# Re-timing of TensorE's side work (fold, turn, tile rows, query products, token and key turns) around the score and sum stream in the attention phase

A Trainium2 kernel in raw Bass, reviewed for correctness before it was run.

## The reference

~~~python
import numpy as np
import jax
import jax.numpy as jnp
def _softmax(x, axis=-1):
    return jax.nn.softmax(x, axis=axis)
def _gelu(x):
    return jax.nn.gelu(x, approximate=True)
def _silu(x):
    return jax.nn.silu(x)
def _sigmoid(x):
    return jax.nn.sigmoid(x)
def _layernorm(x, axis=-1, eps=1e-05):
    m = jnp.mean(x, axis=axis, keepdims=True)
    v = jnp.var(x, axis=axis, keepdims=True)
    return (x - m) / jnp.sqrt(v + eps)
def _scatter_add(tgt, idx, src, axis=0):
    return tgt.at[idx].add(src)
def _segment_sum(src, seg, n):
    return jax.ops.segment_sum(src, seg, n)
kernel_name = 'mk_lm_tower_d1_tok_ids1024_r4_c0cdb6'
def setup_inputs(seed: int=0):
    np.random.seed(seed)
    _w = jnp.asarray
    def _rec_inputs():
        import jax
        import jax.numpy as jnp
        _rk = jax.random.key(seed)
        x = jax.random.randint(jax.random.fold_in(_rk, 1), (4, 1024), 0, 12564, jnp.int32)
        return x
    x = _rec_inputs()
    def _L0_tok_setup():
        import jax, jax.numpy as jnp
        import numpy as np
        VOCAB = 50257
        D_MODEL = 256
        N_BASES = 4
        B, S = (8, 2048)
        key = jax.random.key(seed)
        k1, k2, k3, k4 = jax.random.split(key, 4)
        x = jax.random.randint(k1, (B, S), 0, VOCAB, dtype=jnp.int32).astype(jnp.int64)
        coeff_weight = jax.random.normal(k2, (VOCAB, N_BASES), dtype=jnp.float32)
        base_embed_weight = jax.random.normal(k3, (N_BASES, D_MODEL), dtype=jnp.float32)
        lang_bias = jax.random.normal(k4, (N_BASES, D_MODEL), dtype=jnp.float32)
        return {'x': x, 'lang_id': 2, 'coeff_weight': coeff_weight, 'base_embed_weight': base_embed_weight, 'lang_bias': lang_bias}
    _L0_tok_all = _L0_tok_setup()
    _L0_tok_in = {k: v for k, v in _L0_tok_all.items() if k in ('coeff_weight', 'base_embed_weight', 'lang_bias')}
    del _L0_tok_all
    def _L0_attn_setup():
        import jax, jax.numpy as jnp
        import numpy as np
        import math
        B, S, D, H = (4, 512, 256, 16)
        DK = D // H
        key = jax.random.key(seed)
        ks = jax.random.split(key, 5)
        scale = 1.0 / math.sqrt(D)
        return {'x': jax.random.normal(ks[0], (B, S, D), dtype=jnp.float32), 'Wv': jax.random.normal(ks[1], (D, D), dtype=jnp.float32) * scale, 'bv': jax.random.normal(ks[2], (D,), dtype=jnp.float32) * scale, 'Wo': jax.random.normal(ks[3], (D, D), dtype=jnp.float32) * scale, 'bo': jax.random.normal(ks[4], (D,), dtype=jnp.float32) * scale}
    _L0_attn_all = _L0_attn_setup()
    _L0_attn_in = {k: v for k, v in _L0_attn_all.items() if k in ('Wv', 'bv', 'Wo', 'bo')}
    del _L0_attn_all
    def _L0_ffn_setup():
        import jax, jax.numpy as jnp
        import numpy as np
        NUM_EXPERTS = 8
        TOP_K = 2
        MOE_DIM = 512
        def _moe_forward(x, moe_router, moe_w13, moe_w2):
            b, s, d = x.shape
            x_flat = x.reshape(b * s, d)
            router_logits = jnp.einsum('td,de->te', x_flat, moe_router)
            topk_logits, topk_idx = jax.lax.top_k(router_logits, TOP_K)
            topk_weights = jax.nn.softmax(topk_logits, axis=-1).astype(x.dtype)
            tokens = x_flat.shape[0]
            expert_ids = topk_idx.reshape(tokens * TOP_K)
            dispatch_weights = topk_weights.reshape(tokens * TOP_K)
            sort_idx = jnp.argsort(expert_ids, axis=0)
            token_ids = jnp.arange(tokens * TOP_K, dtype=jnp.int32) // TOP_K
            token_ids_sort = token_ids[sort_idx]
            x_sort = x_flat[token_ids_sort]
            w_sort = dispatch_weights[sort_idx].astype(x_flat.dtype)
            group_sizes = jnp.bincount(expert_ids, length=NUM_EXPERTS).astype(jnp.int32)
            w13_out = jax.lax.ragged_dot(x_sort, moe_w13, group_sizes)
            gate, up = jnp.split(w13_out, [MOE_DIM], axis=-1)
            hidden = jax.nn.silu(gate) * up
            out_dispatch = jax.lax.ragged_dot(hidden, moe_w2, group_sizes)
            out_flat = jnp.zeros_like(x_flat).at[token_ids_sort].add(out_dispatch * w_sort[:, None], mode='drop')
            return out_flat.reshape(b, s, d)
        key = jax.random.key(seed)
        k1, k2, k3, k4 = jax.random.split(key, 4)
        B, S, D = (4, 512, 256)
        x = jax.random.normal(k1, (B, S, D), dtype=jnp.float32)
        moe_router = jax.random.normal(k2, (D, NUM_EXPERTS), dtype=jnp.float32) * 0.02
        moe_w13 = jax.random.normal(k3, (NUM_EXPERTS, D, 2 * MOE_DIM), dtype=jnp.float32) * 0.02
        moe_w2 = jax.random.normal(k4, (NUM_EXPERTS, MOE_DIM, D), dtype=jnp.float32) * 0.02
        return {'x': x, 'moe_router': moe_router, 'moe_w13': moe_w13, 'moe_w2': moe_w2}
    _L0_ffn_all = _L0_ffn_setup()
    _L0_ffn_in = {k: v for k, v in _L0_ffn_all.items() if k in ('moe_router', 'moe_w13', 'moe_w2')}
    del _L0_ffn_all
    return {'x': x, 'L0_tok_coeff_weight': _L0_tok_in['coeff_weight'], 'L0_tok_base_embed_weight': _L0_tok_in['base_embed_weight'], 'L0_tok_lang_bias': _L0_tok_in['lang_bias'], 'L0_attn_Wv': _L0_attn_in['Wv'], 'L0_attn_bv': _L0_attn_in['bv'], 'L0_attn_Wo': _L0_attn_in['Wo'], 'L0_attn_bo': _L0_attn_in['bo'], 'L0_ffn_moe_router': _L0_ffn_in['moe_router'], 'L0_ffn_moe_w13': _L0_ffn_in['moe_w13'], 'L0_ffn_moe_w2': _L0_ffn_in['moe_w2']}
def reference(x, L0_tok_coeff_weight, L0_tok_base_embed_weight, L0_tok_lang_bias, L0_attn_Wv, L0_attn_bv, L0_attn_Wo, L0_attn_bo, L0_ffn_moe_router, L0_ffn_moe_w13, L0_ffn_moe_w2):
    import jax
    import jax.numpy as jnp
    def _L0_tok_ref(x, lang_id, coeff_weight, base_embed_weight, lang_bias):
        import jax, jax.numpy as jnp
        import numpy as np
        VOCAB = 50257
        D_MODEL = 256
        N_BASES = 4
        B, S = (8, 2048)
        coeff = jax.nn.softmax(coeff_weight[x], axis=-1)
        bases = base_embed_weight + lang_bias
        scale = jnp.sqrt(jnp.asarray(bases.shape[1], dtype=bases.dtype))
        out = jnp.einsum('bsn,nd->bsd', coeff, bases) * scale
        out = out + lang_bias[lang_id] * 0.1
        return out
    def _L0_attn_ref(x, Wv, bv, Wo, bo):
        import jax, jax.numpy as jnp
        import numpy as np
        import math
        B, S, D, H = (4, 512, 256, 16)
        DK = D // H
        b, s, d = x.shape
        h, dk = (H, DK)
        p = jnp.einsum('bsd,ed->bse', x, Wv) + bv
        p = p.reshape(b, s, h, dk).transpose(0, 2, 1, 3)
        q = k = v = p
        scores = jnp.einsum('bhqd,bhkd->bhqk', q, k) / math.sqrt(dk)
        attn = jax.nn.softmax(scores, axis=-1)
        out = jnp.einsum('bhqk,bhkd->bhqd', attn, v)
        out = out.reshape(b, s, h * dk)
        return jnp.einsum('bsd,ed->bse', out, Wo) + bo
    def _L0_ffn_ref(x, moe_router, moe_w13, moe_w2):
        import jax, jax.numpy as jnp
        import numpy as np
        NUM_EXPERTS = 8
        TOP_K = 2
        MOE_DIM = 512
        def _moe_forward(x, moe_router, moe_w13, moe_w2):
            b, s, d = x.shape
            x_flat = x.reshape(b * s, d)
            router_logits = jnp.einsum('td,de->te', x_flat, moe_router)
            topk_logits, topk_idx = jax.lax.top_k(router_logits, TOP_K)
            topk_weights = jax.nn.softmax(topk_logits, axis=-1).astype(x.dtype)
            tokens = x_flat.shape[0]
            expert_ids = topk_idx.reshape(tokens * TOP_K)
            dispatch_weights = topk_weights.reshape(tokens * TOP_K)
            sort_idx = jnp.argsort(expert_ids, axis=0)
            token_ids = jnp.arange(tokens * TOP_K, dtype=jnp.int32) // TOP_K
            token_ids_sort = token_ids[sort_idx]
            x_sort = x_flat[token_ids_sort]
            w_sort = dispatch_weights[sort_idx].astype(x_flat.dtype)
            group_sizes = jnp.bincount(expert_ids, length=NUM_EXPERTS).astype(jnp.int32)
            w13_out = jax.lax.ragged_dot(x_sort, moe_w13, group_sizes)
            gate, up = jnp.split(w13_out, [MOE_DIM], axis=-1)
            hidden = jax.nn.silu(gate) * up
            out_dispatch = jax.lax.ragged_dot(hidden, moe_w2, group_sizes)
            out_flat = jnp.zeros_like(x_flat).at[token_ids_sort].add(out_dispatch * w_sort[:, None], mode='drop')
            return out_flat.reshape(b, s, d)
        return _moe_forward(x, moe_router, moe_w13, moe_w2)
    h = _L0_tok_ref(x, 2, L0_tok_coeff_weight, L0_tok_base_embed_weight, L0_tok_lang_bias)
    h = h + _L0_attn_ref(_layernorm(h, axis=-1), L0_attn_Wv, L0_attn_bv, L0_attn_Wo, L0_attn_bo)
    h = h + _L0_ffn_ref(_layernorm(h, axis=-1), L0_ffn_moe_router, L0_ffn_moe_w13, L0_ffn_moe_w2)
    return h
_drawn_inputs = setup_inputs
def setup_inputs(seed=0):
    import zlib
    import numpy as np
    out = dict(_drawn_inputs(seed))
    spreads = {}
    factors = {'L0_attn_bv': 8.0,
     'L0_attn_bo': 8.0,
     'L0_ffn_moe_router': 8.0,
     'L0_ffn_moe_w13': 8.0,
     'L0_ffn_moe_w2': 8.0}
    for name, (base, spread) in spreads.items():
        noise = np.random.default_rng([zlib.crc32(name.encode()), seed]).standard_normal(out[name].shape)
        drawn = base * np.exp(spread * noise) if base else spread * noise
        out[name] = jnp.asarray(drawn.astype(out[name].dtype))
    for name, factor in factors.items():
        out[name] = (out[name] * factor).astype(out[name].dtype)
    return out
~~~

## The kernel before

This version passed the check below.

Parts that the change does not touch are left out, as marked.

~~~python
import math
from contextlib import ExitStack
import concourse.bass as bass
from concourse import mybir
F32 = mybir.dt.float32
BF16 = mybir.dt.bfloat16
F16 = mybir.dt.float16
I32 = mybir.dt.int32
U32 = mybir.dt.uint32
ALU = mybir.AluOpType
ACT = mybir.ActivationFunctionType
X = mybir.AxisListType.X
ds = bass.ds
P = 128
NBATCH, S, D = 4, 1024, 256
T = NBATCH * S
NT = T // P
KT = S // P
H = 16
DK = D // H
NB = 4
NA = NB + 1
E, FF = 8, 512
PART = 32
NSPLIT = 6
HG = H // 4
XR0 = 64
XC0 = XR0 + NA
XROWS = XC0 + NB
QROWS = XROWS + NA * NA
ONE_PAIR = 0x3F803F80
NJ = D // DK
NR = S // NJ
ETILES = 2 * T // P + E
ECOLS = ETILES + 2
USUAL = ETILES - 4
SAFE = 40.0
XW = D + 2
DE = D + E
SLOTS = T // P
TROWS = 3 * P
FREE = 2
XBUF = 4
WIDE, BUFS, RING = 3, 2, 4
EARLY = 3
GROUPS = NBATCH * HG
GITEMS = 4 * 2 * KT
GQUADS = GITEMS // 4
ITEMS = GROUPS * GITEMS
UNITS = -(-ITEMS // WIDE)
EPS = 1e-5
ROOM = 11000
EXPERTS_ROOM = 7200
TINY = 1e-30
class Parts:
    pass
class Carve:
    def __init__(self, room):
        self.room, self.at = room, 0
    def __call__(self, name, shape, dt=F32):
        size = 2 if dt in (BF16, F16) else 4
        n = math.prod(shape[1:])
        words = -(-n * size // 4)
        view = self.room[0:shape[0], self.at:self.at + words]
        self.at += -(-words // 8) * 8
        assert self.at <= self.room.shape[1], (name, self.at, self.room.shape)
        if dt != F32:
            view = view.bitcast(dt)
        if n * size % 4:
            view = view[:, 0:n]
        if len(shape) > 2:
            names = "abcdef"[0:len(shape) - 1]
            view = view.rearrange(f"p ({' '.join(names)}) -> p {' '.join(names)}", **dict(zip(names[1:], shape[2:])))
        return view
class Chain:
    def __init__(self, eng, sem):
# ... lines 77 to 81 left out
def attention(g, ins, out, sem, tmp, early, late, initial):
# ... lines 83 to 94 left out
    ak_one, ak_rep = late("ak_one", [P, KT, PART], BF16), late("ak_rep", [P, KT, 4, PART], BF16)
    quad, a_res = late("quad", [P, KT, NB, NB]), late("a_res", [P, 2, KT, NA])
    tmax, csum, tvar, tseed = late("tmax", [P, KT]), late("csum", [P, KT]), late("tvar", [P, KT]), late("tseed", [P, KT], I32)
    trstd, tt = late("trstd", [P, KT]), late("tt", [P, KT])
# ... lines 99 to 113 left out
    first_rows = tmp.room[:, 0:XBUF * XW]
    assert tmp.at >= XBUF * XW
    qf = tmp("qf", [P, 2, S], BF16)
    bo_wide, m_blk = tmp("bo_wide", [P, 2, H]), tmp("m_blk", [P, 2, 2, 2, NJ, NB])
# ... lines 118 to 132 left out
    WB = 3
# ... lines 134 to 143 left out
    at_row, at_row_i = tmp("at_row", [P, 4]), tmp("at_row_i", [P, 4], I32)
    tmp.at = max(tmp.at, EXPERTS_ROOM)
    w_raw = tmp("w_raw", [P, WB, 2 * FF])
    row_hot = acc_s[:].rearrange("p (k r) -> p k r", k=4)
# ... lines 148 to 167 left out
    ACC, UB = 6, 7
    LAST = GROUPS - 1
    BC, BCT, PROD, M5T, KMOV, MMASK = range(1, 7)
    ZT, TRI, TOT = 256, 288, 288 + 2 * E
# ... lines 172 to 178 left out
    BESIDE = W13 + EARLY
    def raw(n):
        piece = w_raw[:, n % WB, :]
        return piece if n < W13 else piece.rearrange("p (c d) -> p c d", c=4)
    def pieces_of(grp):
        return range(BESIDE * grp // GROUPS, BESIDE * (grp + 1) // GROUPS)
    def unit_items(u):
        return range(WIDE * u, min(WIDE * u + WIDE, ITEMS))
    def place_of(item):
        return item // GITEMS, item % GITEMS // 8, item % 8 // 4, item % 4
    def preparing(grp, step):
        batch = grp // HG + 1
        return batch if initial and grp % HG == step and batch < NBATCH else None
    def tile_of(grp, kk):
        return KT * (grp // HG) + 2 * (grp % HG) + kk
    def sync(sp):
        out_rows = out[0:T].rearrange("(t p) d -> p t d", p=P)
# ... lines 196 to 229 left out
        def heads_of_batches():
            sp.wait_ge(heads_ready, 1)
            for b in range(1, NBATCH):
                sp.dma_start(g.xT[0:XR0, S * b:S * b + S], g.xT[0:XR0, 0:S]).then_inc(heads_in, 16)
        if initial:
            weights_and_keys()
        for grp in range(GROUPS):
            for n in pieces_of(grp):
                load(n)
            if grp == 0:
                if initial:
                    heads_of_batches()
                    sp.wait_ge(consts_ready, 1)
# ... lines 243 to 248 left out
        for n in range(BESIDE, len(pieces)):
            load(n)
        store_x(GROUPS - 2)
        store_h(GROUPS - 1)
        store_x(GROUPS - 1)
        if initial:
            sp.wait_ge(heads_in, 16 * (NBATCH - 1))
            sp.wait_ge(kr_saved, 16)
        for k in range(2):
            sp.wait_ge(h_stored[k], 16 * (GROUPS // 2))
            sp.wait_ge(x_stored[k], 16 * (GROUPS // 2))
    def tensor(pe):
        def query_product(grp, half):
            n, b, hg = 2 * grp + half, grp // HG, grp % HG
            if n >= 1:
                pe.wait_ge(u_read, n)
            if initial and half == 0 and grp == 1:
                pe.wait_ge(pair_copied, KT // 2)
            if initial and half == 0 and hg == 0:
                pe.wait_ge(krb_ready, b + 1)
                pe.wait_ge(xq_copied, b + 1)
            if half == 0 and grp >= 2:
                pe.wait_ge(h_copied, 2 * (grp - 2) + 2)
            pe.matmul(PS[:, UB, :], g.krb[:, b % 2, P * hg:P * hg + P],
                      g.xq[:, S * b + 512 * half:S * b + 512 * half + 512], start=True, stop=True).then_inc(u_mm, 1)
        def scores(u):
            if u >= BUFS:
                pe.wait_ge(exp_done, u - BUFS + 1)
            for i, item in enumerate(unit_items(u)):
                grp, kt, c, slot = place_of(item)
                if item % GITEMS in (0, 4):
                    pe.wait_ge(qf_ready, 2 * grp + 1 + c)
                if initial and item % (HG * GITEMS) == 0:
                    pe.wait_ge(ak_copied, grp // HG + 1)
                r, k0 = slice(32 * slot, 32 * slot + 32), S * (grp // HG) + P * kt
                last = pe.matmul(PS[:, WIDE * (u % BUFS) + i, :], g.ak[r, k0:k0 + P],
                                 qf[r, grp % 2, 512 * c:512 * c + 512], start=True, stop=True)
            last.then_inc(scores_ready, 1)
        def sums(quad):
            grp, kt, c, _ = place_of(4 * quad)
            if quad % GQUADS == 0 and grp >= 1:
                pe.wait_ge(acc_copied, grp)
            if initial and quad % (HG * GQUADS) == 0:
                pe.wait_ge(va_ready, grp // HG + 1)
            pe.wait_ge(exp_done, (4 * quad + 3) // WIDE + 1)
            for slot in range(4):
                last = pe.matmul(PS[32 * slot:32 * slot + 32, ACC, :], g.va[:, KT * (grp // HG) + kt, c, :],
                                 prob[:, (4 * quad + slot) % (RING * WIDE), :],
                                 start=kt == 0 and c == 0, stop=kt == KT - 1 and c == 1)
            last.then_inc(summed, 1)
        def fold(grp):
            pe.wait_ge(acc_copied, grp + 1)
            pe.wait_ge(u_read, min(2 * grp + 4, 2 * GROUPS))
            if grp >= 1:
                pe.wait_ge(rank_read, grp)
            if initial and grp == 0:
                pe.wait_ge(consts_ready, 1)
                pe.wait_ge(pair_copied, KT)
            batch = preparing(grp, 1)
            if batch is not None:
                pe.wait_ge(xT_copied, 2 * batch + 2)
            batch = preparing(grp, 2)
            if batch is not None:
                pe.wait_ge(own_read, batch + 1)
            for i in range(4):
# ... lines 314 to 316 left out
        def turn(grp):
# ... lines 318 to 321 left out
            last.then_inc(z_turned, 1)
        def tile_rows(grp, kk):
            t = tile_of(grp, kk)
            if initial and grp == 0:
                pe.wait_ge(ex_in, 16)
                pe.wait_ge(heads_ready, 1)
                pe.wait_ge(router_copied, 5)
            if initial and grp == HG:
                pe.wait_ge(heads_in, 16 * (NBATCH - 1))
            if kk == 0:
                pe.wait_ge(z_placed, grp + 1)
            else:
                pe.wait_ge(h_copied, 2 * grp + 1)
            pe.matmul(PS[:, UB, 0:DE], g.xT[0:XROWS, P * t:P * t + P], g.resid[:], start=True, stop=False)
# ... lines 336 to 351 left out
        def rank(grp):
            pe.wait_ge(chosen_ready, grp + 1)
            pe.wait_ge(u_read, min(2 * grp + 6, 2 * GROUPS))
            batch = preparing(grp + 1, 1)
            if batch is not None:
                pe.wait_ge(xT_copied, 2 * batch + 1)
            batch = preparing(grp + 1, 2)
            if batch is not None:
                pe.wait_ge(xq_copied, batch + 1)
            if initial and grp + 1 == GROUPS - HG:
                pe.wait_ge(flag_set, 1)
            pick = chosen[:].rearrange("p t e -> p (t e)")
# ... lines 364 to 419 left out
                last = pe.transpose(PS[:, 0, NB * c:NB * c + NB], bc[:, P * c:P * c + P], g.ident[0:NB, 0:NB])
            last.then_inc(pe_step, 1)
            pe.wait_ge(dve_out, BCT)
            pe.wait_ge(wv_in, 16)
            for c in range(2):
                for k in range(2):
                    last = pe.matmul(PS[:, 1, NB * c:NB * c + NB], wvT_s[:, k, P * c:P * c + P], g.bcT[:, k, :],
                                     start=k == 0, stop=k == 1)
            last.then_inc(pe_step, 1)
            pe.wait_ge(dve_out, PROD)
            for k in range(2):
                last = pe.matmul(PS[:, 3, 0:NB * NB], g.ones[:], bc_bc[:, k].rearrange("p m n -> p (m n)"),
                                 start=k == 0, stop=k == 1)
            last.then_inc(pe_step, 1)
            pe.wait_ge(dve_out, KMOV)
            for k in range(2):
                last = pe.matmul(PS[XR0:XC0, 4, :], m5T[:, k, :], kmov[:, k].rearrange("p h r -> p (h r)"),
                                 start=k == 0, stop=k == 1)
            last.then_inc(pe_step, 1)
            for k in range(2):
                last = pe.matmul(PS[0:PART, 6, :], m5_rows[:, k, :], kmov[:, k].rearrange("p h r -> p (h r)"),
                                 start=k == 0, stop=k == 1)
            last.then_inc(pe_step, 1)
            pe.wait_ge(dve_out, MMASK)
            for k in range(2):
                last = pe.matmul(PS[:, 5, 0:H * NA], mod_sel[:], mmask[:, k].rearrange("p h n -> p (h n)"),
                                 start=k == 0, stop=k == 1)
            last.then_inc(pe_step, 1)
        def worst_own():
            pe.wait_ge(all_ready, 1)
            pe.transpose(PS[0:1, UB, 0:H], all_own[:], g.ident[0:H, 0:H]).then_inc(all_mm, 1)
        def after(quad):
            grp, at = quad // GQUADS, quad % GQUADS
            if initial and grp == 0:
                if at == 0:
                    router_mean()
                if at == 1:
                    router_products()
                if at == 3:
                    bias_rows()
                    pe.wait_ge(router_copied, 5)
                if at in (4, 5, 6, 7):
                    pair_product(at - 4)
                if at in (11, 12, 13, 14):
                    pair_product(at - 7)
            if grp >= 1:
                if at == 1:
                    fold(grp - 1)
                if at == 3:
                    turn(grp - 1)
                if at in (5, 6 if grp == LAST else 7):
                    tile_rows(grp - 1, int(at > 5))
            if at in (8, 10) and grp + 1 < GROUPS:
                query_product(grp + 1, int(at == 10))
            if at == 12 and preparing(grp, 1):
                pe.wait_ge(u_read, 2 * grp + 4)
                turn_tokens(preparing(grp, 1), 0, UB)
            if at == 12 and preparing(grp, 2):
                pe.wait_ge(u_read, 2 * grp + 4)
                turn_keys(preparing(grp, 2), UB)
            if at == 12 and initial and grp == GROUPS - HG:
                pe.wait_ge(u_read, 2 * grp + 4)
                worst_own()
            if at == (10 if grp == LAST else 14) and grp >= 1:
                rank(grp - 1)
            if at == 15 and preparing(grp, 1):
                pe.wait_ge(rank_read, grp)
                turn_tokens(preparing(grp, 1), 1, UB)
            if at == 15 and preparing(grp, 2):
                pe.wait_ge(rank_read, grp)
                own_scores(preparing(grp, 2), UB)
        if initial:
            weights_and_keys()
            turn_tokens(0, 0, 0)
            turn_tokens(0, 1, 1)
            turn_keys(0, 2)
            pe.wait_ge(kq_in, 16 * NA)
            pe.wait_ge(kr_copied, 1)
            own_scores(0, 4)
        query_product(0, 0)
        query_product(0, 1)
        for u in range(BUFS - 1):
            scores(u)
        quad = 0
        for u in range(UNITS):
            if u + BUFS - 1 < UNITS:
                scores(u + BUFS - 1)
            while 4 * quad + 3 < WIDE * u and 4 * quad + 3 < ITEMS:
                sums(quad)
                after(quad)
                quad += 1
        while quad < ITEMS // 4:
            sums(quad)
            after(quad)
            quad += 1
        last_residuals()
        fold(LAST)
        turn(LAST)
        last_rows()
        rank(LAST)
        slot_table()
        pe.wait_ge(near_ready, 1)
        pe.matmul(PS[0:1, 5, 0:1], near_p[:], g.ones[:, 0:1], start=True, stop=True).then_inc(near_mm, 1)
        for n in range(12):
            pe.matmul(PS[:, 0, :], g.ones_b[:], g.ak[:, 0:512], start=True, stop=True)
    def gpsimd(pool):
        def low(n):
            pool.wait_ge(w_hi, n + 1)
            pool.tensor_tensor(pieces[n][2], raw(n), pieces[n][1], ALU.subtract).then_inc(w_lo, 1)
        def note(grp):
            pool.wait_ge(pos_ready, grp + 1)
            for k in range(2):
                for kk in range(2):
                    pool.indirect_dma_start(g.slots, bass.IndirectOffsetOnAxis(
                        pos_i[:, grp % 2, 2 * k + kk:2 * k + kk + 1].bitcast(U32), 0),
                        g.pair_no[:, tile_of(grp, kk), k:k + 1], None,
                        bounds_check=TROWS * P - 1, oob_is_err=True).then_inc(noted[grp % 2], 16)
        def gather(batch):
            for t in range(KT * batch, KT * batch + KT):
                pool.indirect_dma_start(g.cw[:, t, :], None, ins["coeff"],
                                        bass.IndirectOffsetOnAxis(g.xi[:, t:t + 1].bitcast(U32), 0)).then_inc(gathered[batch], 16)
        def values(batch):
            pool.wait_ge(xtok_ready, batch + 1)
            for c in range(2):
                last = pool.tensor_copy(g.va[:, KT * batch:KT * batch + KT, c, 8 * c:8 * c + NA], xa)
            last.then_inc(va_ready, 1)
        def constants():
            step = Chain(pool, pool_step)
            own_head = g.xT[0:H, 0:S]
            step(pool.memset(g.xT[0:XR0, 0:S], 0.0))
            step(pool.memset(own_head, 1.0))
            step(pool.affine_select(own_head, own_head, [[1, S]], ALU.is_ge, 0.0, 0, -NR))
            pool.affine_select(own_head, own_head, [[-1, S]], ALU.is_ge, 0.0, NR - 1, NR).then_inc(heads_ready, 1)
            step(pool.memset(g.fold_sel[:], 0.0))
            picks = g.fold_sel[:].rearrange("p (c s r) -> p c s r", c=2, s=4)
            step(pool.affine_select(picks, picks, [[-8, 2], [-32, 4], [-1, 8]], ALU.not_equal, 1.0, 0, 1))
            step(pool.affine_select(tri_f[:], g.ones[:], [[1, P]], ALU.is_gt, 0.0, 0, -1))
# ... lines 557 to 566 left out
            pool.sem_inc(consts_ready, 1)
        if initial:
            pool.iota(mod_i[:], [[1, P]], P, -1).then_inc(const_ready, 1)
            pool.iota(head_i[:], [[P, 2], [-DK, H]], 0, 1).then_inc(const_ready, 1)
# ... lines 571 to 580 left out
        pool.wait_ge(blank_in, 16 * (TROWS // P))
        if initial:
            pool.wait_ge(qf_ready, 1)
            pool.wait_ge(kr_saved, 16)
        for grp in range(GROUPS):
            if preparing(grp, 2) is not None:
                values(preparing(grp, 2))
            if initial and grp == GROUPS - HG:
                pool.wait_ge(krb_ready, NBATCH)
            for n in pieces_of(grp):
# ... lines 591 to 598 left out
        for k in range(2):
            pool.wait_ge(noted[k], 64 * ((GROUPS - k) // 2))
        pool.indirect_dma_start(table_s[:], None, g.table,
                                bass.IndirectOffsetOnAxis(row[:].bitcast(U32), 0),
                                bounds_check=TROWS - 1, oob_is_err=True).then_inc(table_in, 16)
        pool.wait_ge(idx_ready, 1)
        for k in range(2):
            pool.wait_ge(h_stored[k], 16 * (GROUPS // 2))
            pool.wait_ge(x_stored[k], 16 * (GROUPS // 2))
    def lows_left(pool):
        for n in range(BESIDE + WB, len(pieces)):
            pool.wait_ge(w_hi, n + 1)
            pool.tensor_tensor(pieces[n][2], raw(n), pieces[n][1], ALU.subtract).then_inc(w_lo, 1)
    def scalar(act):
        token_units = {(GITEMS * HG * (batch - 1) + 4 * 12) // WIDE: batch for batch in range(1, NBATCH)} if initial else {}
        gap_units = {(GITEMS * (grp + 2) + 4 * 9) // WIDE: grp for grp in range(GROUPS - 2)}
        def gap_exp(grp):
            act.wait_ge(gap_ready, grp + 1)
# ... lines 617 to 623 left out
        def first_tokens():
# ... lines 625 to 634 left out
            act.copy(g.ak[:, 0:S], PS[:, 2, :].bitcast(BF16)).then_inc(ak_copied, 1)
        if initial:
            first_tokens()
        for u in range(UNITS):
            act.wait_ge(scores_ready, u + 1)
            if u >= RING:
                act.wait_ge(summed, (WIDE * (u - RING) + WIDE - 1) // 4 + 1)
            n, buf, at = len(unit_items(u)), WIDE * (u % BUFS), WIDE * (u % RING)
            act.activation(prob[:, at:at + n, :].rearrange("p n q -> p (n q)"),
                           PS[:, buf:buf + n, :].rearrange("p c q -> p (c q)"), ACT.Exp).then_inc(exp_done, 1)
            if u in gap_units:
                gap_exp(gap_units[u])
            if u in token_units:
                exponents(token_units[u])
        gap_exp(GROUPS - 2)
        act.wait_ge(summed, ITEMS // 4)
        act.wait_ge(w_hi, BESIDE)
# ... lines 652 to 663 left out
    def vector(dve):
        link = Chain(dve, dve_step)
        def query_features(grp, half):
# ... lines 667 to 673 left out
            dve.wait_ge(u_step, 2 * n + 2)
            if half == 0 and grp >= 2:
                dve.wait_ge(scores_ready, (GITEMS * (grp - 1) - 1) // WIDE + 1)
            dve.scalar_tensor_tensor(qf[:, grp % 2, 512 * half:512 * half + 512], u2[:], g.part_c[:, 1:2], ures[:],
# ... lines 678 to 698 left out
        def copy_rows(grp, kk):
            dve.wait_ge(h_mm, 2 * grp + kk + 1)
            if kk == 0 and grp >= 2:
                dve.wait_ge(h_stored[grp % 2], 16 * (grp // 2))
            dve.tensor_copy(h1s[:, grp % 2, kk, :], PS[:, kk if grp == LAST else UB, 0:DE]).then_inc(h_copied, 1)
        def choose(grp):
            logit = h1s[:, grp % 2, :, D:DE]
            dve.wait_ge(h_copied, 2 * grp + 2)
            for kk in range(2):
                last = dve.max(top[:, kk, :], logit[:, kk, :])
            link(last)
            for kk in range(2):
# ... lines 711 to 794 left out
        def tiles_out():
            count = run[:, GROUPS % 2, 0, :]
            dve.wait_ge(rank_read, GROUPS)
            link(dve.tensor_tensor(ahead[:], count, g.expert_base[:], ALU.subtract))
            link(dve.tensor_scalar(count_i[:], ahead[:], float(P - 1), None, ALU.add))
# ... lines 800 to 824 left out
        def slots_out():
# ... lines 826 to 828 left out
            link(dve.tensor_scalar(second_i[:], slot_i[:], 1, None, ALU.bitwise_and))
            dve.tensor_copy(g.second[:], second_i[:])
        def near_out():
            link(dve.tensor_tensor(apart[:], apart[:], first[3][:].unsqueeze(1).to_broadcast([P, NT, E]), ALU.mult))
# ... lines 833 to 837 left out
        def tokens_shifted(batch):
            cw = g.cw[:, KT * batch:KT * batch + KT]
            dve.wait_ge(gathered[batch], 16 * KT)
            link(dve.tensor_reduce(tmax[:], cw, X, ALU.max))
            dve.tensor_tensor(cw, cw, tmax[:].unsqueeze(2).to_broadcast([P, KT, NB]), ALU.subtract).then_inc(submax, 1)
        def tokens_varied(batch):
# ... lines 844 to 847 left out
            link(dve.tensor_tensor(z_c, cw, csum[:].unsqueeze(2).to_broadcast([P, KT, NB]), ALU.mult))
            link(dve.tensor_tensor(quad[:], z_c.unsqueeze(3).to_broadcast([P, KT, NB, NB]),
                                   z_c.unsqueeze(2).to_broadcast([P, KT, NB, NB]), ALU.mult))
            qv = quad[:].rearrange("p t m n -> p t (m n)")
            link(dve.tensor_tensor(qv, qv, g.vb[:].unsqueeze(1).to_broadcast([P, KT, NB * NB]), ALU.mult))
            link(dve.reduce_sum(tvar[:], qv, X))
            link(dve.tensor_scalar(tvar[:], tvar[:], 0.0, EPS, ALU.max, ALU.add))
        def tokens_normal(batch):
            link(dve.tensor_scalar(tseed[:], tvar[:].bitcast(I32), 1, None, ALU.logical_shift_right))
# ... lines 857 to 861 left out
            if batch >= 1:
                dve.wait_ge(va_ready, batch)
            else:
                dve.memset(xa[:, :, NB:NA], 1.0)
            link(dve.scalar_tensor_tensor(xa[:, :, 0:NB], z_c, -0.125, trstd[:].unsqueeze(2).to_broadcast([P, KT, NB]), ALU.mult, ALU.mult))
# ... lines 867 to 869 left out
        def tokens_split(batch):
            slots = ak_one[:, :, 0:NSPLIT * NA].rearrange("p t (s n) -> p t s n", n=NA)
            def twice(src):
                return src.unsqueeze(2).to_broadcast([P, KT, 2, NA])
            dve.tensor_copy(slots[:, :, 5], xa)
            link(dve.tensor_copy(slots[:, :, 0:4:3], twice(xa)))
# ... lines 876 to 889 left out
        def own_top(batch, bank):
            dve.wait_ge(own_mm, batch + 1)
            for c in range(2):
                last = dve.tensor_reduce(own[:, c, batch:batch + 1], PS[PART * c:PART * c + H, bank, :].unsqueeze(1), X, ALU.max)
            last.then_inc(own_read, 1)
        def shift_rows(batch):
            dve.wait_ge(own_read, batch + 1)
            link(dve.tensor_tensor(own[:, 2, batch:batch + 1], own[:, 0, batch:batch + 1], own[:, 1, batch:batch + 1], ALU.max))
            link(dve.tensor_scalar(shift_p[:, batch:batch + 1], own[:, 2, batch:batch + 1], -1.0, None, ALU.mult))
            dve.tensor_scalar(g.krb[PART:PART + H, batch % 2, :], g.pat[:], shift_p[:, batch:batch + 1], None, ALU.mult).then_inc(krb_ready, 1)
        def worst_ready():
            dve.tensor_reduce(all_own[:], own[:, 2, :].unsqueeze(1), X, ALU.max).then_inc(all_ready, 1)
        def flag_out():
            dve.wait_ge(all_mm, 1)
            link(dve.tensor_reduce(worst[:, 0:1], PS[0:1, UB, 0:H], X, ALU.max))
            link(dve.tensor_scalar(worst[:, 1:2], worst[:, 0:1], SAFE, None, ALU.is_le))
            dve.tensor_scalar(g.flag[:], worst[:, 1:2], -1.0, 1.0, ALU.mult, ALU.add).then_inc(flag_set, 1)
# ... lines 907 to 1013 left out
        def pairs_last():
            for k in range(KT // 2, KT):
                pair_out(k)
                if k + 2 < KT:
                    pair_blocks(k + 2)
        if initial:
            weights_and_keys()
        query_features(0, 0)
        query_features(0, 1)
        if initial:
            dve.scalar_tensor_tensor(g.krb[0:PART, 1, :], k2[:], g.part_c[0:PART, 1:2], kres[:], ALU.mult, ALU.add)
            dve.memset(g.resid[:], 0.0)
            pairs_first()
        for grp in range(GROUPS):
            if preparing(grp - 1, 1):
                tokens_out(preparing(grp - 1, 1), 1)
            if preparing(grp - 1, 2):
                own_top(preparing(grp - 1, 2), UB)
            if grp == (1 if initial else 0):
                if initial:
                    dve.wait_ge(consts_ready, 1)
                link(dve.tensor_copy(run[:, 0, 0, :], g.expert_base[:]))
# ... lines 1036 to 1057 left out
            if preparing(grp, 3):
                shift_rows(preparing(grp, 3))
            if initial and grp == GROUPS - HG:
                worst_ready()
            if grp >= 1:
                copy_rows(grp - 1, 1)
            if grp + 1 < GROUPS:
                query_features(grp + 1, 0)
            if grp >= 1:
                choose(grp - 1)
            if grp + 1 < GROUPS:
                query_features(grp + 1, 1)
            if initial and grp == 0:
                pairs_last()
            if grp >= 2:
# ... lines 1073 to 1082 left out
            if preparing(grp, 2):
                keys_out(preparing(grp, 2))
            if initial and grp == GROUPS - HG:
                flag_out()
            if 1 <= grp < LAST:
                rank_read_out(grp - 1)
            dve.wait_ge(summed, GQUADS * (grp + 1))
            dve.tensor_scalar(acc_s[:], PS[:, ACC, :], TINY, None, ALU.add).then_inc(acc_copied, 1)
        fold_out(LAST)
# ... lines 1092 to 1108 left out
        flags_out()
    return sync, gpsimd, lows_left, vector, scalar, tensor
def row_maxima(g, sem, tmp):
    PS = g.PS
    xTr, xtile = tmp("xTr", [P, T]), tmp("xtile", [XROWS, 2, P])
    part, rest = tmp("rm_part", [H, 2, 512], BF16), tmp("rm_rest", [H, 2, 512])
    u_s, rmax = tmp("u_s", [P, HG, 4, P]), tmp("rmax", [P, NT, H])
    kr = tmp("rm_kr", [XC0, H * PART])
    kr_back = sem("rm_kr_back")
# ... lines 1118 to 1127 left out
    def vector(dve):
# ... lines 1129 to 1133 left out
        with dve.Fori(0, NBATCH) as b:
            with dve.Fori(0, KT) as q:
# ... lines 1136 to 1140 left out
                for k in range(4):
                    r = slice(32 * k, 32 * k + 32)
                    last = dve.tensor_copy(u_s[r, :, k, :], PS[r, 0, :].rearrange("p (h q) -> p h q", h=HG))
                last.then_inc(u_copied, 1)
                for h in range(H):
                    dve.wait_ge(scored, t * H + h + 1 + FREE)
                    m = 2 + 2 * (h % 2)
                    dve.tensor_reduce(rmax[:, ds(t, 1), h], PS[:, m:m + 2, :].rearrange("p b k -> p (b k)").unsqueeze(1), X, ALU.max).then_inc(maxed, 1)
        dve.wait_ge(maxed, NT * H + FREE)
        dve.tensor_scalar(rmax[:], rmax[:], -1.0, None, ALU.mult).then_inc(negated, 1)
# ... lines 1151 to 1165 left out
    def tensor(pe):
# ... lines 1167 to 1170 left out
        with pe.Fori(0, NBATCH) as b:
            with pe.Fori(0, KT) as q:
                t = b * KT + q
                pe.wait_ge(tile_in, t + 1)
                pe.wait_ge(u_copied, t + FREE)
                for k in range(HG):
                    last = pe.matmul(PS[:, 0, P * k:P * k + P], kr[XR0:XC0, P * k:P * k + P], xtile[XR0:XC0, 0, :],
                                     start=True, stop=True)
                last.then_inc(u_mm, 1)
                pe.wait_ge(u_copied, t + 1 + FREE)
                for h in range(H):
                    m = 2 + 2 * (h % 2)
                    pe.wait_ge(maxed, t * H + max(h - 1, 0) + FREE)
                    for c in range(2):
                        last = pe.matmul(PS[:, m + c, :], u_s[:, h // 4, h % 4, :],
# ... lines 1186 to 1188 left out
        for n in range(8):
            for i in range(4):
                last = pe.transpose(PS[0:H, n, P * i:P * i + P], rmax[:, 4 * n + i, :], g.ident[:])
            last.then_inc(turned, 1)
    return sync, vector, tensor
def experts(g, out, sem, tmp, lows_left):
    PS = g.PS
# ... lines 1196 to 1206 left out
    weighed, w_lo, flags_ready = sem("weighed"), sem("w_lo"), sem("flags_ready")
    assert tmp.at <= EXPERTS_ROOM
    xT_in = [sem(f"xT_in{k}") for k in range(XBUF)]
    YB, HTB = (6, 7), 0
    hid_turned, hi_ready, lo_ready = sem("hid_turned"), sem("hi_ready"), sem("lo_ready")
    def up_bank(k):
        return 1 + 2 * (k % 2)
    def steps(eng, body):
        eng.wait_ge(flags_ready, 2)
# ... lines 1216 to 1224 left out
    def sync(sp):
# ... lines 1226 to 1233 left out
        def body(i, last):
            for k in range(XBUF):
                if not last:
                    turn_hidden(k, i * XBUF + k)
                    turn_x(k, i + 1)
# ... lines 1239 to 1243 left out
    def gpsimd(pool):
# ... lines 1245 to 1253 left out
        def scatter(m, apart):
            if m >= 2:
                pool.wait_ge(y_out[m % 2], 16 * (m // 2))
                pool.sem_inc(y_free, 1)
            if m >= 1 and apart == 1:
                pool.wait_ge(y_out[(m - 1) % 2], 16 * ((m - 1) // 2 + 1))
            pool.wait_ge(y_copied, m + 1 + FREE)
# ... lines 1261 to 1280 left out
    def tensor(pe):
        def expert(j):
            col = j + 1
            return pe.value_load(g.tile_expert[0:1, ds(col, 1) if not isinstance(col, int) else slice(col, col + 1)],
                                 min_val=0, max_val=E - 1)
        def up(k, j, e):
# ... lines 1287 to 1307 left out
        def body(i, last):
            for k in range(XBUF):
                j = i * XBUF + k
                now = expert(j)
                if last and k == XBUF - 1:
                    pe.wait_ge(lo_ready, 1)
                else:
                    pe.wait_ge(hT_in[k], 16 * i + 16)
                if not last:
                    coming = expert(j + XBUF)
                    pe.wait_ge(xT_in[k], 16 * i + 32)
                down(k, j, now)
                if not last:
                    up(k, j + XBUF, coming)
                elif k == 0:
# ... lines 1323 to 1331 left out
    def scalar(act):
# ... lines 1333 to 1343 left out
        def body(i, last):
            for k in range(XBUF):
                j = i * XBUF + k
                copy_y(k, j)
                if not last:
                    silu(k, j + XBUF)
                elif k == 0:
# ... lines 1351 to 1353 left out
    def vector(dve):
        def hidden(k, j, round_):
            pair = xs_w[:, k, D:XW].bitcast(F32)
            dve.wait_ge(xT_in[k], 16 * round_ + 16)
            dve.tensor_scalar(weight[:, k % 2:k % 2 + 1], g.second[:, ds(j, 1) if not isinstance(j, int) else slice(j, j + 1)],
                              pair[:, 1:2], pair[:, 0:1], ALU.mult, ALU.add).then_inc(weighed, 1)
            dve.wait_ge(weighed, j + 1)
# ... lines 1361 to 1368 left out
        def body(i, last):
            for k in range(XBUF):
                hidden(k, i * XBUF + k, i)
                if not last or k < XBUF - 1:
                    halved(k, i * XBUF + k)
                else:
                    dve.wait_ge(hi_ready, 1)
                    dve.tensor_tensor(hidT[:, k, 4:8, :], PS[:, HTB, :].rearrange("p (c r) -> p c r", c=4), hidT[:, k, 0:4, :],
                                      ALU.subtract).then_inc(lo_ready, 1)
        dve.sem_inc(hid_ready, FREE)
        steps(dve, body)
    return sync, gpsimd, vector, scalar, tensor
def tower(nc, ins, out):
    with ExitStack() as whole:
        def held(name, shape, dt=F32):
            return whole.enter_context(nc.sbuf_tensor(name, shape, dt))
        made = {}
        def sem(name):
            if name not in made:
                made[name] = whole.enter_context(nc.semaphore(name))
            return made[name]
        g = Parts()
        g.PS = whole.enter_context(nc.psum_tensor("PS", [P, 8, 512], F32))
        g.xrows = nc.dram_tensor("xrows", (T, XW), I32, kind="Internal").ap()
        g.kr_rows = nc.dram_tensor("kr_rows", (NA, H * PART), F32, kind="Internal").ap()
        g.slots = nc.dram_tensor("slots", (TROWS * P, 1), I32, kind="Internal").ap()
# ... lines 1395 to 1405 left out
        g.flag, g.more, g.warm = held("flag", [1, 1], I32), held("more", [1, 1], I32), held("warm", [1, 1])
        g.idx_tok, g.second = held("idx_tok", [P, ECOLS], I32), held("second", [P, ECOLS])
        g.tile_expert = held("tile_expert", [1, ECOLS + 1], I32)
        g.iota_e = g.iota_r[:, 0:E]
# ... lines 1410 to 1428 left out
        def sem_again(name):
            return sem(name + "_again" if name in by_software else name)
        def both(first, second):
            def program(eng):
                first(eng)
                second(eng)
            return program
        sp_a, pool_a, lows_a, dve_a, act_a, pe_a = attention(g, ins, out, sem, Carve(room[:]), Carve(early), Carve(late), True)
        sp_e, pool_e, dve_e, act_e, pe_e = experts(g, out, sem, Carve(room[:]), lows_a)
        used = [made[name] for name in made if name != "met" and name not in by_software and not name.startswith("gathered")]
        sp_r, dve_r, pe_r = row_maxima(g, sem, Carve(room[:]))
        sp_b, pool_b, lows_b, dve_b, act_b, pe_b = attention(g, ins, out, sem_again, Carve(room[:]), Carve(early), Carve(late), False)
# ... lines 1441 to 1444 left out
        def again(eng, run, *programs):
            run(eng)
            needed = eng.value_load(g.flag[0:1, 0:1], min_val=0, max_val=1)
            with eng.If(needed > 0):
                for n, program in enumerate(programs):
                    meet(eng, n + 1)
                    if program is not None:
                        program(eng)
        def clear(pool):
# ... lines 1454 to 1471 left out
def kernel(**inputs):
# ... lines 1473 to 1494 left out
    ins = {name: nc.dram_tensor(name, a.shape, mb.dt.from_np(a.dtype), kind="ExternalInput").ap()
           for name, a in arrays.items()}
    out = nc.dram_tensor("out", (T + 2 * P, D), F32, kind="ExternalOutput").ap()
    tower(nc, ins, out)
    r = run(nc, [arrays], core_ids=[0])
    return r.results[0]["out"][:T].reshape(NBATCH, S, D)
~~~

## The change

With three items to a unit and four to a quad, every fourth unit has no quad of sums behind it, and TensorE has slack there. The change finds that gap in each group (`first_gap`) and counts the previous group's fold, turn, tile rows and the next group's query products from it, instead of from fixed quad numbers. When a gap follows a quad that is not its group's last, its side work is held in `waiting` and issued after the next unit's scores, so that ScalarE receives its scores before TensorE turns to other work.

~~~diff
--- before.py
+++ after.py
@@ -461,24 +461,27 @@
                 if at in (4, 5, 6, 7):
                     pair_product(at - 4)
                 if at in (11, 12, 13, 14):
                     pair_product(at - 7)
+            f = first_gap(grp)
+            second = f + 4 if grp == LAST else f + 6
             if grp >= 1:
-                if at == 1:
+                if at == f:
                     fold(grp - 1)
-                if at == 3:
+                if at == f + 1:
                     turn(grp - 1)
-                if at in (5, 6 if grp == LAST else 7):
-                    tile_rows(grp - 1, int(at > 5))
-            if at in (8, 10) and grp + 1 < GROUPS:
-                query_product(grp + 1, int(at == 10))
-            if at == 12 and preparing(grp, 1):
+                if at in (f + 3, second):
+                    tile_rows(grp - 1, int(at == second))
+            if at in (f + 7, f + 9) and grp + 1 < GROUPS:
+                query_product(grp + 1, int(at == f + 9))
+            ready = max(12, f + 10)
+            if at == ready and preparing(grp, 1):
                 pe.wait_ge(u_read, 2 * grp + 4)
                 turn_tokens(preparing(grp, 1), 0, UB)
-            if at == 12 and preparing(grp, 2):
+            if at == ready and preparing(grp, 2):
                 pe.wait_ge(u_read, 2 * grp + 4)
                 turn_keys(preparing(grp, 2), UB)
-            if at == 12 and initial and grp == GROUPS - HG:
+            if at == ready and initial and grp == GROUPS - HG:
                 pe.wait_ge(u_read, 2 * grp + 4)
                 worst_own()
             if at == (10 if grp == LAST else 14) and grp >= 1:
                 rank(grp - 1)
@@ -487,8 +490,12 @@
                 turn_tokens(preparing(grp, 1), 1, UB)
             if at == 15 and preparing(grp, 2):
                 pe.wait_ge(rank_read, grp)
                 own_scores(preparing(grp, 2), UB)
+        def first_gap(grp):
+            return next(at for at in (1, 2, 3) if gap_follows(GQUADS * grp + at))
+        def gap_follows(quad):
+            return quad % 3 == 2
         if initial:
             weights_and_keys()
             turn_tokens(0, 0, 0)
             turn_tokens(0, 1, 1)
@@ -499,16 +506,24 @@
         query_product(0, 0)
         query_product(0, 1)
         for u in range(BUFS - 1):
             scores(u)
-        quad = 0
+        quad, waiting = 0, None
         for u in range(UNITS):
             if u + BUFS - 1 < UNITS:
                 scores(u + BUFS - 1)
+            if waiting is not None:
+                after(waiting)
+                waiting = None
             while 4 * quad + 3 < WIDE * u and 4 * quad + 3 < ITEMS:
                 sums(quad)
-                after(quad)
+                if gap_follows(quad) and quad % GQUADS != GQUADS - 1:
+                    waiting = quad
+                else:
+                    after(quad)
                 quad += 1
+        if waiting is not None:
+            after(waiting)
         while quad < ITEMS // 4:
             sums(quad)
             after(quad)
             quad += 1
~~~

## The check

The check is the build for the chip, then a run in the instruction-level simulator with its race detector on. The run must end, and the outputs must be finite and agree with the reference within bounds. The ways it can end:

A. it passes
B. a data race: two accesses to the same memory (SBUF, PSUM or DRAM) that nothing orders, a PSUM bank conflict among them
C. a semaphore race: a wait that different increments can meet, or an increment or clear that is not ordered with a wait and can change what the wait sees
D. deadlock or hang: instructions wait on each other for ever, whether the build finds the cycle, the simulator stops, or the run times out
E. NaN or inf turns up in an output or on the way
F. wrong values: finite, but they differ from the reference by more than the check allows
G. a read of memory that was never written or still holds another tile's data, or an access out of bounds
H. the build refuses the kernel: no space, an operand or instruction that the hardware rules do not allow, or a check of the builder such as low-precision accumulation
I. the chip stops the program with an error

## The review, before the run

**Schedule arithmetic.** GROUPS = 16, GQUADS = 16, UNITS = 342. Since 16 mod 3 = 1, `first_gap` gives f = 2, 1, 3, repeating from group 0, with f = 2 in LAST. The `next(...)` always finds a value.

**The `waiting` loop: safe.** One more unit adds three items, so the `while` admits at most one quad per unit. Quad 2 runs at u = 4 and quad 3 at u = 6, so u = 5 is a gap. `after(waiting)` always precedes the next `sums`, so order is kept. Quad 254 is held at u = 340 and flushed at 341. Quad 255 runs in the tail.

**Order from group 1 on: safe.** For f = 3 the order is fold 3, turn 4, rows 6 and 9, query 10 and 12, ready 13, rank 14, tokens 15. For f = 1 and 2 the sequence is the same. LAST has 2, 3, 5, 6 and rank 10. This matches VectorE's order: `copy_rows`, `query_features`, `choose`, `query_features`, then the rest.

**Scores of the next group: safe.** The next group's first scores come after quad 13's sums, so both query products are already issued. The `qf_ready` wait can be met.

**Group 0: the place of least trust.** Here f = 2, so the query products for group 1 move from quads 8 and 10 to 9 and 11. The pair products did not move: `if at in (11, 12, 13, 14): pair_product(at - 7)`. That block stands earlier in `after`, so at quad 11 `pair_product(4)` now precedes `query_product(1, 1)`. Before, `query_product(1, 1)` came first, at quad 10.

Which bank do the pair products use? Banks 0 to 5 hold scores (WIDE * BUFS) and bank 6 is ACC, so only UB is left. Two waits agree: `query_product(1, 0)` waits `pair_copied, KT // 2`, and `fold(0)` waits `pair_copied, KT`. `query_product` writes all of `PS[:, UB, :]`, so the two share every column that a pair product writes.

VectorE's order in group 0 is unchanged: `query_features(1, 0)`, `query_features(1, 1)`, then `pairs_last()`, which begins with `pair_out(4)`. Since `pairs_last` makes only blocks 6 and 7, blocks 4 and 5 come from `pairs_first`. A wait on the blocks therefore cannot protect UB from `pair_product(4)`.

In the passing version, `pair_product(4)` overwrote UB after `query_product(1, 1)`. It therefore needed a wait that `query_features(1, 1)` had read UB, which means `u_read` at 4. Its body is not shown, but a race-free earlier version requires such a wait.

Counts: group 0's two halves bring `u_read` to 2 and `query_features(1, 0)` brings it to 3. The fourth comes only from `query_features(1, 1)`, which needs the fourth `u_mm`. That comes from `query_product(1, 1)`, now behind the waiting `pair_product(4)` in TensorE's own queue. TensorE waits for VectorE and VectorE waits for TensorE. ScalarE then runs out of scores and everything stops.

If that wait did not exist, `pair_product(4)` would overwrite UB while `query_features(1, 0)` may still read it. `query_product(1, 1)` would then destroy the pair block before `pair_out(4)`, because it waits only for `u_read` 3. That would be a race or wrong values, not a pass.

**Second doubt, group 8.** f = 3 puts `query_product(9, 1)` at quad 140, whose sums need units 0 to 187 exponentiated. ScalarE stops for `exponents(3)` after unit 186. If VectorE does `tokens_shifted` after `query_features(9, 1)`, that is another cycle. The order is in lines not shown.

**Other checks.** h_copied in `query_product` is met, as rows f+6 precede query f+7. `rank` waits `u_read` 2·grp+4 in the calling group, met after query f+9. `sums` of the next group waits `acc_copied`, and every `after` it needs has been issued. Shapes, dtypes, banks and numerics are untouched. The second run (`initial` False) has no pair products.

Chances: A 5%, B 5%, C 1%, D 85%, E 0.5%, F 2%, G 0.5%, H 0.5%, I 0.5%.

Forecast: D.

## The result

The version deadlocked.

~~~text
DeadlockException: Deadlock detected!
simulate(): machine quiescent with 41 timeline(s) still parked — deadlock:
  core 0 I-12565: parked on DeviceAcquire { device: Engine { engine: PE, component: WAIT_STAGE }, role: OTHER, parts: DeviceParts { mask: 65535, mode: 0 } }
  core 0 I-12565: parked on SemWait { wait: SyncWait { sync_type: semaphore, id: 138, ant_name: Some("u_read"), wait_mode: sem_ge_imm, wait_value: Some(4), wait_reg: None }, receive_overhead_ns: 29 }
  core 0 I-12566: parked on DeviceAcquire { device: Engine { engine: PE, component: WAIT_STAGE }, role: OTHER, parts: DeviceParts { mask: 65535, mode: 0 } }
  core 0 I-12568: parked on DeviceAcquire { device: Engine { engine: PE, component: WAIT_STAGE }, role: OTHER, parts: DeviceParts { mask: 65535, mode: 0 } }
  core 0 I-12570: parked on DeviceAcquire { device: Engine { engine: PE, component: WAIT_STAGE }, role: OTHER, parts: DeviceParts { mask: 65535, mode: 0 } }
  core 0 I-12571: parked on DeviceAcquire { device: Engine { engine: PE, component: WAIT_STAGE }, role: OTHER, parts: DeviceParts { mask: 65535, mode: 0 } }
  core 0 I-12572: parked on DeviceAcquire { device: Engine { engine: PE, component: WAIT_STAGE }, role: OTHER, parts: DeviceParts { mask: 65535, mode: 0 } }
  core 0 I-12574: parked on DeviceAcquire { device: Engine { engine: PE, component: WAIT_STAGE }, role: OTHER, parts: DeviceParts { mask: 65535, mode: 0 } }
  core 0 I-12575: parked on DeviceAcquire { device: Engine { engine: PE, component: WAIT_STAGE }, role: OTHER, parts: DeviceParts { mask: 65535, mode: 0 } }
  core 0 I-4866: parked on SemWait { wait: SyncWait { sync_type: semaphore, id: 137, ant_name: Some("u_mm"), wait_mode: sem_ge_imm, wait_value: Some(4), wait_reg: None }, receive_overhead_ns: 7 }
  core 0 I-4868: parked on DeviceAcquire { device: Engine { engine: DVE, component: WAIT_STAGE }, role: OTHER, parts: DeviceParts { mask: 65535, mode: 0 } }
  core 0 I-4870: parked on DeviceAcquire { device: Engine { engine: DVE, component: WAIT_STAGE }, role: OTHER, parts: DeviceParts { mask: 65535, mode: 0 } }
  core 0 I-4872: parked on DeviceAcquire { device: Engine { engine: DVE, component: WAIT_STAGE }, role: OTHER, parts: DeviceParts { mask: 65535, mode: 0 } }
  core 0 I-4874: parked on DeviceAcquire { device: Engine { engine: DVE, component: WAIT_STAGE }, role: OTHER, parts: DeviceParts { mask: 65535, mode: 0 } }
  core 0 I-749: parked on SemWait { wait: SyncWait { sync_type: semaphore, id: 157, ant_name: Some("pos_ready"), wait_mode: sem_ge_imm, 
~~~

## The repair

A later version passed the same check. Against the failing version:

~~~diff
--- before.py
+++ after.py
@@ -465,20 +465,22 @@
             f = first_gap(grp)
             second = f + 4 if grp == LAST else f + 6
             if grp >= 1:
                 if at == f:
                     fold(grp - 1)
                 if at == f + 1:
                     turn(grp - 1)
                 if at in (f + 3, second):
                     tile_rows(grp - 1, int(at == second))
-            if at in (f + 7, f + 9) and grp + 1 < GROUPS:
+            if at in (f + 7, f + 9) and 1 <= grp < GROUPS - 1:
                 query_product(grp + 1, int(at == f + 9))
+            if at in (8, 10) and grp == 0:
+                query_product(1, int(at == 10))
             ready = max(12, f + 10)
             if at == ready and preparing(grp, 1):
                 pe.wait_ge(u_read, 2 * grp + 4)
                 turn_tokens(preparing(grp, 1), 0, UB)
             if at == ready and preparing(grp, 2):
                 pe.wait_ge(u_read, 2 * grp + 4)
                 turn_keys(preparing(grp, 2), UB)
             if at == ready and initial and grp == GROUPS - HG:
                 pe.wait_ge(u_read, 2 * grp + 4)
~~~

## Why

**The lines.** For group 0, `first_gap(0)` is 2: quads 1 and 2 are tried, and `gap_follows` asks for `quad % 3 == 2`. The changed lines

`if at in (f + 7, f + 9) and grp + 1 < GROUPS:`
`query_product(grp + 1, int(at == f + 9))`

then issue `query_product(1, 0)` at quad 9 and `query_product(1, 1)` at quad 11. The passing version issued them at quads 8 and 10. The line `if at in (11, 12, 13, 14): pair_product(at - 7)` did not move, and it stands earlier in `after`. So at quad 11 `pair_product(4)` now comes before `query_product(1, 1)` in TensorE's stream.

**Code order on TensorE.** `query_product(0, 0)`, `query_product(0, 1)`, `query_product(1, 0)` at quad 9, `pair_product(4)` at quad 11, `query_product(1, 1)` right behind it.

**Code order on VectorE.** `query_features(0, 0)`, `query_features(0, 1)`, then in group 0 `query_features(1, 0)`, `query_features(1, 1)`, `pairs_last()`.

**The counts.** Each query product increments `u_mm` once, so three of them bring it to 3. Their reads bring `u_read` to 3. The fourth `u_read` follows `query_features(1, 1)`, which needs the fourth `u_mm`, and only `query_product(1, 1)` gives that.

The message shows both ends. PE is parked on `u_read` with `wait_value: Some(4)`. Another timeline is parked on `u_mm` with `wait_value: Some(4)`, and the instructions queued after it are on DVE. TensorE's wait stands ahead of `query_product(1, 1)`, which VectorE needs. VectorE's wait stands ahead of the read that TensorE needs. Neither can move.

**Which PE instruction waits.** The body of `pair_product` is not printed. The other printed waits for `u_read` 4 are in `fold(0)` and `query_product(2, 0)`, both behind `query_product(1, 1)`. The `ready` lines do nothing in group 0, since `preparing(0, 1)` and `preparing(0, 2)` are None and `GROUPS - HG` is 12. A wait for 4 in work ahead of quad 9 would have stopped the passing version as well. That leaves `pair_product(4)`.

Its bank points the same way: scores hold banks 0 to 5 and sums hold `ACC`, so a pair product has only `UB`, which in the passing order `pair_product(4)` may overwrite only after VectorE has read the fourth query product.

The wait for `pos_ready`, which in the printed code stands in GpSimd's `note`, is most likely a consequence: the positions depend on ranks that TensorE and VectorE never reach.

**The repair.** `1 <= grp < GROUPS - 1` takes group 0 out of the gap-based times. `if at in (8, 10) and grp == 0:` puts its two query products back at quads 8 and 10. The fourth `u_mm` then stands ahead of `pair_product(4)`, so VectorE can read it and raise `u_read` to 4. This cures the cycle by restoring the order; no wait is removed or weakened.

The `waiting` hold, the gap-based fold, turn and tile rows, the `ready` times, and the query products of groups 1 to 14 are as in the failing version, and the repaired version passes with them. They are not the fault. Moving only the second half ahead of quad 11 would probably also do (not run).

**Not settled.** The wait inside `pair_product`, the `u_mm` wait inside `query_features` and the increments of `u_read` are not printed, and the message is cut off. The link from I-12565 to `pair_product(4)` rests on elimination.

## On a chip

The same circular wait would hang a chip: each engine has its own instruction stream and meets the others only through semaphores, and the Trainium skill's page "Debugging Trainium Hangs" names unsatisfiable semaphore waits as a cause of hangs. TensorE's reordering would not break the cycle, because the Trainium skill's page "TensorE: Matmul & The Clock Gate" says that only weight loads are pulled ahead and matmuls stay in program order. This rests on those pages and the code; no chip run is shown.

## The review in hindsight

The review named the fault and chose the right letter. The deciding step was to compare the moved work with the work that stayed: "The pair products did not move", and at quad 11 "`pair_product(4)` now precedes `query_product(1, 1)`". It then inferred the unseen wait from the bank layout and from the earlier pass, and counted `u_read` to 3 with the fourth stuck behind TensorE's own queue. The message shows both of those waits, `u_read` 4 and `u_mm` 4.

Its "Second doubt, group 8" was a possible further cycle, left open for lack of the hidden lines. The repair keeps `f + 9` for groups 1 to 14, so `query_product(9, 1)` is still issued at quad 140, and that version passes. The doubt is thereby closed, and the review had rightly ranked it below group 0.

## What to carry to other kernels

When work is moved in one engine's stream, list all the other work of that stream that shares its bank or semaphore and check that their order is unchanged, above all at trips where two items now fall on the same step. Work out the first trip separately, since start-up work often exists only there. Where a body is not in view, ask which wait the earlier version must have held to be safe, and count whether the increment that meets it still comes first.
